# Two-layer vision transformer with mixture-of-experts and ternary feed-forward

A Trainium2 kernel in raw Bass, and a series of changes to it. Each change is traced through the code, then its result is given.

The kernel runs 32 images in 11 groups of three through two transformer layers: stage A is attention plus top-two expert routing, and stage B is attention plus a feed-forward with ternary weights. Each engine has its own instruction stream. After a first `stage_a(0)` the tensor, scalar and vector streams run `both(a, b)`, which interleaves stage A of group a with stage B of group a - 1, and they finish with `stage_b(NG - 1)`. Stage A cycles through three PSUM banks in the order of `A_SLOTS` and stage B through five in the order of `B_SLOTS`; `claim` makes the tensor engine wait until the previous occupant of a bank has been drained. Other ordering between engines comes from counting semaphores, such as `full` and `drained`, whose targets grow with the group number.

## The inputs

The reference program's inputs, by name, type and shape:

~~~text
x: float32 [32, 3, 96, 96]
L0_tok_W: float32 [256, 768]
L0_tok_b: float32 [256]
L0_tok_cls_token: float32 [1, 1, 256]
L0_tok_pos_embedding: float32 [1, 37, 256]
L0_attn_q_heads: float32 [256, 256]
L0_attn_k_heads: float32 [256, 256]
L0_attn_v_heads: float32 [256, 256]
L0_attn_output_proj: float32 [256, 256]
L0_ffn_Wr: float32 [8, 256]
L0_ffn_We: float32 [8, 256, 256]
L1_attn_w_q: float32 [16, 64, 256]
L1_attn_w_k: float32 [16, 64, 256]
L1_attn_w_v: float32 [16, 64, 256]
L1_attn_w_o: float32 [1024, 256]
L1_ffn_w_gate: float32 [1024, 256]
L1_ffn_w_up: float32 [1024, 256]
L1_ffn_w_down: float32 [256, 1024]
~~~

## The kernel

This version passes the check below. Parts that the changes do not touch are left out, as marked.

~~~python
from contextlib import ExitStack
import numpy as np
import concourse.bass as bass
from concourse import mybir
F32 = mybir.dt.float32
F32R = mybir.dt.float32r
BF16 = mybir.dt.bfloat16
U32 = mybir.dt.uint32
ALU = mybir.AluOpType
ACT = mybir.ActivationFunctionType
AX = mybir.AxisListType
B, SIDE, PATCH, CH = 32, 96, 16, 3
PER_SIDE = SIDE // PATCH
S = PER_SIDE * PER_SIDE + 1
D = 256
PD = CH * PATCH * PATCH
IMG = 3
GT = IMG * S
NG = -(-B // IMG)
KP = PD // 128
KD = D // 128
H = 16
QUADS = 4
# ... lines 24 to 26 left out
KO = W1 // 128
E = 8
CAP = int(S * 2 / E * 1.5) + 1
FF = 1024
KF = FF // 128
EPS = 1e-5
MASKED = -1e30
ROUND = 1.5 * 2.0 ** 23
def fillings(kind, numbers, ahead=0):
    return [(kind, u, ahead) for u in numbers]
A_SLOTS = (fillings("s0", (2, 3)) + fillings("p0", range(QUADS)) + fillings("o0", (0,)) + fillings("t0", (0,))
           + fillings("y0", (0,)) + fillings("h1t", (0,)) + fillings("tok", (0,), 1) + fillings("logit", (0,))
           + fillings("moe", (0,)) + fillings("place", (0,)) + fillings("moe", (1, 2, 3)) + fillings("qk0", (0,), 1)
           + fillings("v0", (0,), 1) + fillings("s0", (0, 1), 1))
B_SLOTS = (fillings("qk1", (3,)) + fillings("v1", (0,)) + fillings("s1", range(QUADS)) + fillings("v1", (1,))
# ... lines 42 to 44 left out
A_BANKS, B_BANKS = 3, 5
assert len(A_SLOTS) % A_BANKS == 0 and len(B_SLOTS) % B_BANKS == 0
KINDS = list(dict.fromkeys(k for k, _, _ in A_SLOTS + B_SLOTS))
FILLS = {k: [x for x, _, _ in A_SLOTS + B_SLOTS].count(k) for k in KINDS}
def vit_tower(nc, xp, consts, pos, cls, tokb, tokw, qk0w, v0w, o0w, wr, we, qk1w, v1w, o1w, wg, wu, wd, out):
    ctx = ExitStack()
    with ctx:
        def sb(name, shape, dt=F32):
            return ctx.enter_context(nc.sbuf_tensor(name, shape, dt))
        def sem(name):
            return ctx.enter_context(nc.semaphore(name))
# ... lines 56 to 179 left out
        banks = [ctx.enter_context(nc.psum_tensor(f"bank{i}", [128, 512], F32)) for i in range(8)]
        full = {k: sem("full_" + k) for k in KINDS}
        drained = {k: sem("drained_" + k) for k in KINDS if k not in ("s0", "s1", "y0", "gu")}
        w_in = {k: sem("in_" + k) for k in
                ["const", "tok", "l0", "wr", "we", "qk1", "v1", "o1", "gate", "up", "down"]}
        part_hi, part_lo = sem("part_hi"), sem("part_lo")
        h1t_parts, h2t_parts, t1_hi = sem("h1t_parts"), sem("h2t_parts"), sem("t1_hi")
# ... lines 187 to 191 left out
        winv_ready, gu_sq_ready, gu_size_ready = sem("winv_ready"), sem("gu_sq_ready"), sem("gu_size_ready")
        wclip, wround, wq_ready = sem("wclip"), sem("wround"), sem("wq_ready")
        wsum_full = sem("wsum_full")
        nmax_ready = [sem("nmax0_ready"), sem("nmax1_ready")]
# ... lines 196 to 219 left out
        def drained_when(kind, u, g):
# ... lines 221 to 228 left out
            return drained[kind], FILLS[kind] * g + u + 1
        def claim(pe, stage, kind, u, g):
            slots, n = (A_SLOTS, A_BANKS) if stage == "A" else (B_SLOTS, B_BANKS)
            at = [x[:2] for x in slots].index((kind, u))
            turn = g - slots[at][2]
            while True:
                at -= n
                if at < 0:
                    at, turn = at + len(slots), turn - 1
                k, v, ahead = slots[at]
                if not isinstance(g, int):
                    pe.wait_ge(*drained_when(k, v, turn + ahead))
                elif turn + ahead >= NG:
                    continue
                elif turn + ahead >= 0:
                    pe.wait_ge(*drained_when(k, v, turn + ahead))
                return bank_of(stage, kind, u)
# ... lines 246 to 249 left out
        def _(sp):
            sp.dma_start(cst[:, :], consts).then_inc(w_in["const"], 16)
            sp.dma_start(pos_t[:, :, :], pos).then_inc(w_in["const"], 16)
            sp.dma_start(cls_t[:, :], cls).then_inc(w_in["const"], 16)
            sp.dma_start(tokb_t[:, :], tokb).then_inc(w_in["const"], 16)
            sp.dma_start(tokw_t[:, :, :], tokw).then_inc(w_in["tok"], 16)
            sp.dma_start(x_in[:, :, :], xp[0]).then_inc(x_ready, 16)
            sp.dma_start(qk0w_t[:, :, :], qk0w).then_inc(w_in["l0"], 16)
            sp.dma_start(v0w_t[:, :, :], v0w).then_inc(w_in["l0"], 16)
            sp.dma_start(o0w_t[:, :, :], o0w).then_inc(w_in["l0"], 16)
            sp.dma_start(wr_t[:, :, :], wr).then_inc(w_in["wr"], 16)
            sp.dma_start(we_raw, we).then_inc(w_in["we"], 16)
            sp.wait_ge(full["tok"], 1)
            sp.dma_start(x_in[:, :, :], xp[1]).then_inc(x_ready, 16)
            sp.dma_start(gate_raw, wg).then_inc(w_in["gate"], 16)
            sp.dma_start(v1w_raw, v1w).then_inc(w_in["v1"], 16)
            sp.dma_start(o1w_raw, o1w).then_inc(w_in["o1"], 16)
            sp.dma_start(qk1w_t[:, :, :], qk1w).then_inc(w_in["qk1"], 16)
            sp.wait_ge(part_lo, 2)
            sp.dma_start(up_raw, wu).then_inc(w_in["up"], 16)
            sp.wait_ge(part_lo, 6)
            sp.dma_start(down_raw, wd).then_inc(w_in["down"], 16)
            def store(g):
                sp.wait_ge(out_ready, g + 1)
                sp.dma_start(out[g], res[:, :]).then_inc(out_done, 16)
            with sp.Fori(1, NG - 1) as g:
                sp.wait_ge(full["tok"], g + 1)
                sp.dma_start(x_in[:, :, :], xp[g + 1]).then_inc(x_ready, 16)
                store(g - 1)
            store(NG - 2)
            store(NG - 1)
            sp.wait_ge(out_done, 16 * NG)
        @block.tensor
        def _(pe):
            def mm(o, l, r, first=True, last=True):
                return nc.tensor.matmul(o, l, r, start=first, stop=last)
            def mm_parts(o, l_hi, l_lo, r_hi, r_lo, first, last):
                mm(o, l_hi, r_hi, first, False)
                mm(o, l_hi, r_lo, False, False)
                return mm(o, l_lo, r_hi, False, last)
            def embed(g, halves=(0, 1)):
                if halves[0] == 0:
                    claim(pe, "A", "tok", 0, g)
                    pe.wait_ge(x_ready, 16 * g + 16)
                ps = bank_of("A", "tok")
                for m in halves:
                    for k in range(KP):
                        last = mm(ps[:, m * GT:(m + 1) * GT], tokw_t[:, k, m * 128:(m + 1) * 128], x_in[:, k, :],
                                  k == 0, k == KP - 1)
                if halves[-1] == KD - 1:
                    last.then_inc(full["tok"], 1)
            def project0(g, blocks=range(4)):
                if blocks[0] == 0:
                    claim(pe, "A", "qk0", 0, g)
                    pe.wait_ge(drained["tok"], g + 1)
                ps = bank_of("A", "qk0")
                for m in blocks:
                    for k in range(KD):
                        last = mm(ps[:, m * GT:(m + 1) * GT], qk0w_t[:, k, m * 128:(m + 1) * 128], h0t[:, k, :],
                                  k == 0, k == KD - 1)
                if blocks[-1] == 3:
                    last.then_inc(full["qk0"], 1)
            def values0(g):
                ps = claim(pe, "A", "v0", 0, g)
                for k in range(KD):
                    last = mm(ps[0:GT, 0:D], h0t[:, k, :], v0w_t[:, k, :], k == 0, k == KD - 1)
                last.then_inc(full["v0"], 1)
            def mask(ps):
                mm(ps[0:GT, 0:4 * GT], ident_b[0:GT, 0:GT], mask_b[:, :, :], True, False)
            def scores0(g, j):
                ps = claim(pe, "A", "s0", j, g)
                if j == 0:
                    pe.wait_ge(drained["qk0"], g + 1)
                mask(ps)
                for i in range(4):
                    r = slice(32 * j, 32 * j + 32)
                    last = mm(ps[0:GT, i * GT:(i + 1) * GT], q0[r, i % 2, i // 2, :], k0[r, i // 2, :], False, i == 3)
                last.then_inc(full["s0"], 1)
            def flip_probs(g, layer, j):
                ps = claim(pe, "AB"[layer], f"p{layer}", j, g)
                pe.wait_ge(probs[layer], QUADS * g + j + 1)
                src = (p0, p1)[layer]
                for i in range(4):
                    last = nc.tensor.transpose(ps[0:GT, i * GT:(i + 1) * GT], src[:, 4 * j + i, :], ident[0:GT, 0:GT])
                last.then_inc(full[f"p{layer}"], 1)
            def mix0(g, j):
                if j == 0:
                    claim(pe, "A", "o0", 0, g)
                    pe.wait_ge(drained["v0"], g + 1)
                ps = bank_of("A", "o0")
                pe.wait_ge(drained["p0"], QUADS * g + j + 1)
                for h in range(4 * j, 4 * j + 4):
                    last = mm(ps[0:GT, h * (D0 + 1):(h + 1) * (D0 + 1)], p0t[:, h, :], v0[:, h, :])
                if j == QUADS - 1:
                    last.then_inc(full["o0"], 1)
            def out0_flip(g):
                ps = claim(pe, "A", "t0", 0, g)
                pe.wait_ge(drained["o0"], g + 1)
                for k in range(KD):
                    last = nc.tensor.transpose(ps[:, k * GT:(k + 1) * GT], o0[:, k * 128:(k + 1) * 128], ident[0:GT, 0:GT])
                last.then_inc(full["t0"], 1)
            def out0(g):
                ps = claim(pe, "A", "y0", 0, g)
                pe.wait_ge(drained["t0"], g + 1)
                for k in range(KD):
                    mm(ps[0:GT, 0:D], o0t[:, k, :], o0w_t[:, k, :], k == 0, False)
                for k in range(KD):
                    last = mm(ps[0:GT, k * 128:(k + 1) * 128], h0t[:, k, :], ident, False, k == KD - 1)
                last.then_inc(full["y0"], 1)
            def h1_flip(g):
                ps = claim(pe, "A", "h1t", 0, g)
                pe.wait_ge(h1_ready, g + 1)
                for k in range(KD):
                    last = nc.tensor.transpose(ps[:, k * GT:(k + 1) * GT], h1[:, k * 128:(k + 1) * 128], ident[0:GT, 0:GT])
                last.then_inc(full["h1t"], 1)
            def route(g):
                ps = claim(pe, "A", "logit", 0, g)
                pe.wait_ge(drained["h1t"], g + 1)
                for k in range(KD):
                    last = mm(ps[0:GT, 0:E], h1t[:, k, :], wr_t[:, k, :], k == 0, k == KD - 1)
                last.then_inc(full["logit"], 1)
            def experts(g, u):
                ps = claim(pe, "A", "moe", u, g)
                if u == 0:
                    pe.wait_ge(h1t_parts, g + 1)
                c = slice(u * 512, (u + 1) * 512)
                for k in range(KD):
                    last = mm_parts(ps[0:GT, :], h1t_hi[:, k, :], h1t_lo[:, k, :], we_hi[:, k, c], we_lo[:, k, c],
                                    k == 0, k == KD - 1)
                last.then_inc(full["moe"], 1)
            def places(g):
                ps = claim(pe, "A", "place", 0, g)
                pe.wait_ge(chosen_ready, g + 1)
                mm(ps[0:GT, 0:E], before_b[:, :], chosen[:, :]).then_inc(full["place"], 1)
            def h2_flip(g):
                ps = claim(pe, "B", "h2t", 0, g)
                pe.wait_ge(h2_ready, g + 1)
                for k in range(KD):
                    last = nc.tensor.transpose(ps[:, k * GT:(k + 1) * GT], h2[:, k * 128:(k + 1) * 128], ident[0:GT, 0:GT])
                last.then_inc(full["h2t"], 1)
            def project1(g, u):
                ps = claim(pe, "B", "qk1", u, g)
                if u == 0:
                    pe.wait_ge(drained["h2t"], g + 1)
# ... lines 394 to 397 left out
                last.then_inc(full["qk1"], 1)
            def values1(g, u):
                ps = claim(pe, "B", "v1", u, g)
                if u == 0:
                    pe.wait_ge(h2t_parts, g + 1)
                c = slice(u * 512, (u + 1) * 512)
                for k in range(KD):
                    last = mm_parts(ps[0:GT, :], h2t_hi[:, k, :], h2t_lo[:, k, :], v1w_hi[:, k, c], v1w_lo[:, k, c],
                                    k == 0, k == KD - 1)
                last.then_inc(full["v1"], 1)
            def scores1(g, j):
                ps = claim(pe, "B", "s1", j, g)
                pe.wait_ge(drained["qk1"], 4 * g + 2 * (j // 2) + 2)
                mask(ps)
# ... lines 412 to 416 left out
            def mix1(g, j):
                ps = claim(pe, "B", "o1", j, g)
                if j == 0:
                    pe.wait_ge(drained["v1"], 2 * g + 2)
# ... lines 421 to 425 left out
            def out1_flip(g, u):
                ps = claim(pe, "B", "t1", u, g)
                pe.wait_ge(drained["o1"], QUADS * g + 2 * u + 2)
                for i in range(4):
                    c = (4 * u + i) * 128
                    last = nc.tensor.transpose(ps[:, i * GT:(i + 1) * GT], o1[:, c:c + 128], ident[0:GT, 0:GT])
                last.then_inc(full["t1"], 1)
            def out1(g, half):
                ps = claim(pe, "B", "y1", 0, g) if half == 0 else bank_of("B", "y1")
                pe.wait_ge(drained["t1"], 2 * g + half + 1)
                for k in range(4 * half, 4 * half + 4):
                    last = mm_parts(ps[0:GT, 0:D], o1t_hi[:, k, :], o1t_lo[:, k, :], o1w_hi[:, k, :], o1w_lo[:, k, :],
                                    k == 0, k == KO - 1)
                if half:
                    last.then_inc(full["y1"], 1)
            def xq_flip(g):
                ps = claim(pe, "B", "xqt", 0, g)[:, :].bitcast(BF16)
                pe.wait_ge(xq_ready, g + 1)
                for k in range(KD):
                    last = nc.tensor.transpose(ps[:, k * 112:k * 112 + GT], xq[:, k * 128:(k + 1) * 128], ident_b[0:GT, 0:GT])
                last.then_inc(full["xqt"], 1)
            def gate_up(g, u):
                ps = claim(pe, "B", "gu", u, g)
                if u == 0:
                    pe.wait_ge(drained["xqt"], g + 1)
                    pe.wait_ge(wq_ready, 3)
                w = (gate_q, up_q)[u % 2]
                for k in range(KD):
                    last = mm(ps[0:GT, :], xqt[:, k, :], w[:, k, (u // 2) * 512:(u // 2) * 512 + 512], k == 0, k == KD - 1)
                last.then_inc(full["gu"], 1)
            def hq_flip(g, u):
                ps = claim(pe, "B", "hqt", u, g)[:, :].bitcast(BF16)
                pe.wait_ge(hq_ready, 2 * g + u + 1)
                for i in range(4):
# ... lines 460 to 462 left out
            def down(g):
                ps = claim(pe, "B", "down", 0, g)
                pe.wait_ge(drained["hqt"], 2 * g + 2)
                for k in range(KF):
# ... lines 467 to 471 left out
            def stage_a(g):
                embed(g)
                pe.wait_ge(w_in["l0"], 48)
                project0(g)
                values0(g)
                pe.wait_ge(tables_ready, 6)
                for j in range(QUADS):
                    scores0(g, j)
                for j in range(QUADS):
                    flip_probs(g, 0, j)
                for j in range(QUADS):
                    mix0(g, j)
                out0_flip(g)
                out0(g)
                sum_sizes(0, 2)
                h1_flip(g)
                embed(g + 1)
                pe.wait_ge(w_in["wr"], 16)
                route(g)
                pe.wait_ge(part_lo, 4)
                experts(g, 0)
                places(g)
                experts(g, 1)
                experts(g, 2)
                experts(g, 3)
                project0(g + 1)
                values0(g + 1)
                scores0(g + 1, 0)
                scores0(g + 1, 1)
                h2_flip(g)
                sum_sizes(2, 1)
                pe.wait_ge(w_in["qk1"], 16)
                for u in range(3):
                    project1(g, u)
            def stage_b(g):
                project1(g, 3)
                values1(g, 0)
                for j in range(QUADS):
                    scores1(g, j)
                values1(g, 1)
                for j in range(QUADS):
                    flip_probs(g, 1, j)
                mix1(g, 0)
                mix1(g, 1)
                out1_flip(g, 0)
                mix1(g, 2)
                mix1(g, 3)
                out1(g, 0)
                out1_flip(g, 1)
                out1(g, 1)
                xq_flip(g)
                for u in range(4):
                    gate_up(g, u)
                for u in range(2):
                    hq_flip(g, u)
                down(g)
            def both(a, b, more=True):
                scores0(a, 2)
                scores0(a, 3)
                project1(b, 3)
                flip_probs(a, 0, 0)
                values1(b, 0)
                flip_probs(a, 0, 1)
                for j in range(QUADS):
                    scores1(b, j)
                    if j < 2:
                        flip_probs(a, 0, 2 + j)
                    if j == 3:
                        values1(b, 1)
                    mix0(a, j)
                for j in range(QUADS):
                    flip_probs(b, 1, j)
                out0_flip(a)
                mix1(b, 0)
                mix1(b, 1)
                out0(a)
                out1_flip(b, 0)
                mix1(b, 2)
                mix1(b, 3)
                out1(b, 0)
                out1_flip(b, 1)
                h1_flip(a)
                if more:
                    embed(a + 1, (0,))
                route(a)
                if more:
                    embed(a + 1, (1,))
                experts(a, 0)
                places(a)
                out1(b, 1)
                experts(a, 1)
                experts(a, 2)
                experts(a, 3)
                if more:
                    project0(a + 1, (0, 1))
                xq_flip(b)
                if more:
                    project0(a + 1, (2, 3))
                for u in range(4):
                    gate_up(b, u)
                if more:
                    values0(a + 1)
                    scores0(a + 1, 0)
                h2_flip(a)
                if more:
                    scores0(a + 1, 1)
                project1(a, 0)
                project1(a, 1)
                hq_flip(b, 0)
                hq_flip(b, 1)
                project1(a, 2)
                down(b)
            pe.wait_ge(w_in["const"], 64)
            pe.wait_ge(w_in["tok"], 16)
            stage_a(0)
            pe.wait_ge(part_lo, 6)
            pe.wait_ge(wmean_ready, 2)
            both(1, 0)
            with pe.Fori(2, NG - 1) as g:
                both(g, g - 1)
            both(NG - 1, NG - 2, more=False)
            stage_b(NG - 1)
        @block.scalar
        def _(act):
            def copy(o, i, scale=1.0):
                return nc.scalar.activation(o, i, ACT.Copy, scale=scale)
            def rows(ps, n):
                return ps[:, 0:n * GT].rearrange("p (k t) -> p k t", k=n)
            def keep_qk0(g):
                act.wait_ge(full["qk0"], g + 1)
                ps = rows(bank_of("A", "qk0"), 4)
                for par in range(2):
                    nc.scalar.activation(q0[:, par, :, :], ps[:, 0:2, :], ACT.Copy, scale=parity[:, par:par + 1])
                copy(k0[:, :, :], ps[:, 2:4, :]).then_inc(drained["qk0"], 1)
            def keep_v0(g):
                act.wait_ge(full["v0"], g + 1)
                ps = bank_of("A", "v0")
                copy(v0[:, :, 0:D0], ps[0:GT, 0:D].rearrange("p (h d) -> p h d", h=H)).then_inc(drained["v0"], 1)
            def exponentials(g, layer, j):
                act.wait_ge(shifted[layer], QUADS * g + j + 1)
                p = (p0, p1)[layer][:, 4 * j:4 * j + 4, :]
                nc.scalar.activation(p, p, ACT.Exp).then_inc(probs[layer], 1)
            def keep_flipped(g, layer, j):
                act.wait_ge(full[f"p{layer}"], QUADS * g + j + 1)
                ps = bank_of("AB"[layer], f"p{layer}", j)
                copy((p0t, p1t)[layer][:, 4 * j:4 * j + 4, :], rows(ps, 4)[0:GT]).then_inc(drained[f"p{layer}"], 1)
# ... lines 618 to 667 left out
            def stage_a(g):
                keep_qk0(g)
                keep_v0(g)
                act.wait_ge(w_in["we"], 16)
                for j in range(QUADS):
                    exponentials(g, 0, j)
                    weight_hi(we_part[0], we_raw, slice(1024 * j, 1024 * j + 1024))
                for j in range(QUADS):
                    keep_flipped(g, 0, j)
                act.wait_ge(w_in["v1"], 16)
                weight_hi(v1w_part[0], v1w_raw, slice(0, 2048))
                keep_o0t(g)
                act.wait_ge(w_in["o1"], 16)
                weight_hi(o1w_part[0], o1w_raw, slice(0, 2048))
                keep_flipped_rows(g, "A", "h1t", h1t[:, :, :], h1t_hi[:, :, :])
                ternary_round(0)
                gap_exp(g)
                ternary_round(1)
                keep_qk0(g + 1)
                keep_v0(g + 1)
                keep_flipped_rows(g, "B", "h2t", h2t[:, :, :], h2t_hi[:, :, :])
                act.wait_ge(part_lo, 5)
                for u in range(3):
                    keep_qk1(g, u)
                exponentials(g + 1, 0, 0)
                exponentials(g + 1, 0, 1)
                ternary_round(2)
            def stage_b(g):
# ... lines 696 to 710 left out
                keep_hqt(g, 1)
            def both(a, b, more=True):
                exponentials(a, 0, 2)
                keep_qk1(b, 3)
                keep_flipped(a, 0, 0)
                exponentials(a, 0, 3)
                keep_flipped(a, 0, 1)
                keep_v1(b, 0)
                for j in range(QUADS):
                    if j < 2:
                        keep_flipped(a, 0, 2 + j)
                    exponentials(b, 1, j)
                keep_v1(b, 1)
                for j in range(QUADS):
                    keep_flipped(b, 1, j)
                keep_o0t(a)
                keep_o1t_hi(b, 0)
                keep_o1t_hi(b, 1)
                keep_flipped_rows(a, "A", "h1t", h1t[:, :, :], h1t_hi[:, :, :])
                gap_exp(a)
                round_x(b)
                keep_xqt(b)
                if more:
                    keep_qk0(a + 1)
                relu_gate(b, 0)
                relu_gate(b, 1)
                if more:
                    keep_v0(a + 1)
                keep_flipped_rows(a, "B", "h2t", h2t[:, :, :], h2t_hi[:, :, :])
                round_h1(b)
                keep_qk1(a, 0)
                keep_qk1(a, 1)
                keep_hqt(b, 0)
                keep_hqt(b, 1)
                keep_qk1(a, 2)
                if more:
                    exponentials(a + 1, 0, 0)
                    exponentials(a + 1, 0, 1)
# ... lines 749 to 752 left out
            with act.Fori(2, NG - 1) as g:
                both(g, g - 1)
            both(NG - 1, NG - 2, more=False)
            stage_b(NG - 1)
        @block.vector
        def _(dve):
            def keep_h0t(g):
                dve.wait_ge(full["tok"], g + 1)
                ps = bank_of("A", "tok")[:, 0:KD * GT].rearrange("p (k i s) -> p k i s", k=KD, i=IMG)
                for k in range(KD):
                    last = nc.vector.tensor_tensor(h0t[:, k, :].rearrange("p (i s) -> p i s", i=IMG), ps[:, k],
                                                   pos_t[:, k:k + 1, :].to_broadcast([128, IMG, S]), ALU.add)
                last.then_inc(drained["tok"], 1)
            def shift(g, layer, j):
                dve.wait_ge(full[f"s{layer}"], QUADS * g + j + 1)
# ... lines 768 to 794 left out
            def o1t_low(g, u):
                dve.wait_ge(t1_hi, 2 * g + u + 1)
                c = slice(4 * u, 4 * u + 4)
                ps = bank_of("B", "t1", u)[:, 0:4 * GT].rearrange("p (k t) -> p k t", k=4)
                nc.vector.tensor_tensor(o1t_lo[:, c, :], ps, o1t_hi[:, c, :].bitcast(F32), ALU.subtract).then_inc(drained["t1"], 1)
# ... lines 800 to 805 left out
            def norm0_back(g):
                standardise(g, 0, h1[:, :], bank_of("A", "y0")[0:GT, 0:D]).then_inc(h1_ready, 1)
            def choose(g):
                dve.wait_ge(full["logit"], g + 1)
                dve.nop(nofuse=True)
                lg = bank_of("A", "logit")[0:GT, 0:E]
                nc.vector.max(top[:, :], lg).then_inc(top_ready, 1)
                dve.wait_ge(top_ready, g + 1)
                dve.nop(nofuse=True)
                nc.vector.max_index(top_at[:, :], top[:, :], lg).then_inc(drained["logit"], 1)
                nc.vector.tensor_tensor(gap[:, :], top[:, 1:2], top[:, 0:1], ALU.subtract).then_inc(gap_ready, 1)
                dve.wait_ge(drained["logit"], g + 1)
                nc.vector.tensor_copy(top_atf[:, :], top_at[:, 0:2]).then_inc(atf_ready, 1)
                dve.wait_ge(atf_ready, g + 1)
                nc.vector.tensor_scalar(first[:, :], iota, top_atf[:, 0:1], None, ALU.is_equal).then_inc(onehot_ready, 1)
                nc.vector.tensor_scalar(second[:, :], iota, top_atf[:, 1:2], None, ALU.is_equal).then_inc(onehot_ready, 1)
                dve.wait_ge(onehot_ready, 2 * g + 2)
                nc.vector.tensor_tensor(chosen[:, :], first[:, :], second[:, :], ALU.add).then_inc(chosen_ready, 1)
            def gate_sum(g):
                dve.wait_ge(egap_ready, g + 1)
                nc.vector.tensor_scalar(esum[:, :], egap[:, :], 1.0, None, ALU.add).then_inc(esum_ready, 1)
                nc.vector.scalar_tensor_tensor(gate1[:, :], second[:, :], egap[:, :], first[:, :], ALU.mult, ALU.add).then_inc(gate1_ready, 1)
            def gate_share(g):
                dve.wait_ge(esum_ready, g + 1)
                nc.vector.reciprocal(share[:, :], esum[:, :]).then_inc(share_ready, 1)
            def gate_softmax(g):
                dve.wait_ge(share_ready, g + 1)
                dve.wait_ge(gate1_ready, g + 1)
                nc.vector.tensor_scalar(gate2[:, :], gate1[:, :], share[:, :], None, ALU.mult).then_inc(gate2_ready, 1)
            def gate_keep(g):
                dve.wait_ge(full["place"], g + 1)
                dve.wait_ge(gate2_ready, g + 1)
                nc.vector.scalar_tensor_tensor(gates[:, :], bank_of("A", "place")[0:GT, 0:E], float(CAP), gate2[:, :],
                                               ALU.is_lt, ALU.mult).then_inc(drained["place"], 1)
            def add_experts(g, u):
                dve.wait_ge(full["moe"], 4 * g + u + 1)
                if u == 0:
                    dve.wait_ge(drained["place"], g + 1)
                ps = bank_of("A", "moe", u)
                for i in range(2):
                    e = 2 * u + i
                    if e > 0:
                        dve.wait_ge(drained["moe"], E * g + e)
                    nc.vector.scalar_tensor_tensor(acc[:, :], ps[0:GT, i * D:(i + 1) * D], gates[:, e:e + 1],
                                                   (h1 if e == 0 else acc)[:, :], ALU.mult, ALU.add).then_inc(drained["moe"], 1)
            def norm1_front(g):
                dve.wait_ge(drained["moe"], E * g + E)
                variance(g, 1, acc[:, :])
            def norm1_back(g):
                standardise(g, 1, h2[:, :], acc[:, :]).then_inc(h2_ready, 1)
            def norm2_front(g):
                dve.wait_ge(full["y1"], g + 1)
                nc.vector.tensor_tensor(z1[:, :], bank_of("B", "y1")[0:GT, 0:D], h2[:, :], ALU.add).then_inc(drained["y1"], 1)
                dve.wait_ge(drained["y1"], g + 1)
                variance(g, 2, z1[:, :])
            def norm2_back(g):
                standardise(g, 2, h3[:, :], z1[:, :]).then_inc(h3_ready, 1)
            def x_max(g):
                dve.wait_ge(h3_ready, g + 1)
                nc.vector.tensor_reduce(xmax[:, :], h3[:, :], AX.X, ALU.max, apply_absolute_value=True).then_inc(xmax_ready, 1)
            def x_step(g):
                dve.wait_ge(xmax_ready, g + 1)
                nc.vector.tensor_scalar(xstep[:, :], xmax[:, :], EPS, 1.0 / 127.0, ALU.max, ALU.mult).then_inc(xstep_ready, 1)
            def x_scale(g):
                dve.wait_ge(xstep_ready, g + 1)
                nc.vector.reciprocal(xscale[:, :], xstep[:, :]).then_inc(xscale_ready, 1)
            def x_quantised(g):
                dve.wait_ge(xr_ready, g + 1)
                nc.vector.tensor_scalar(xq[:, :], xr[:, :], ROUND, 127.0, ALU.subtract, ALU.min).then_inc(xq_ready, 1)
            def h_step(g):
                nc.vector.tensor_tensor(xstep2[:, :], xstep[:, :], xstep[:, :], ALU.mult).then_inc(xstep2_ready, 1)
                dve.wait_ge(xstep2_ready, g + 1)
                nc.vector.scalar_tensor_tensor(hstep[:, :], xstep2[:, :], xstep[:, :], gu_size[0:GT, :], ALU.mult, ALU.mult).then_inc(hstep_ready, 1)
# ... lines 879 to 918 left out
            def stage_a(g):
                keep_h0t(g)
                for j in range(QUADS):
                    shift(g, 0, j)
                    weight_lo(j + 1, we_part, we_raw, slice(1024 * j, 1024 * j + 1024))
                ternary_sum(0, "gate")
                ternary_sum(1, "up")
                normalise(g, 0, 0, H, D0, o0[:, :])
                norm0_front(g)
                ternary_sizes(0, 2)
                norm0_back(g)
                weight_lo(5, v1w_part, v1w_raw, slice(0, 2048))
                weight_lo(6, o1w_part, o1w_raw, slice(0, 2048))
                dve.wait_ge(part_lo, 5)
                nc.vector.memset(v1[:, :, D1:D1 + 1], 1.0)
                choose(g)
                gate_sum(g)
                gate_share(g)
                gate_softmax(g)
                keep_h0t(g + 1)
                gate_keep(g)
                ternary_keep(0)
                for u in range(4):
                    add_experts(g, u)
                norm1_front(g)
                norm1_back(g)
                ternary_sum(2, "down")
                shift(g + 1, 0, 0)
                shift(g + 1, 0, 1)
                ternary_keep(1)
                ternary_sizes(2, 1)
            def stage_b(g):
                for j in range(QUADS):
                    shift(g, 1, j)
                for j in range(2):
                    normalise(g, 1, j, 4, D1, o1[:, 256 * j:256 * j + 256])
                o1t_low(g, 0)
                for j in range(2, QUADS):
                    normalise(g, 1, j, 4, D1, o1[:, 256 * j:256 * j + 256])
                o1t_low(g, 1)
                norm2_front(g)
                norm2_back(g)
                x_max(g)
                x_step(g)
                x_scale(g)
                x_quantised(g)
                h_step(g)
                h_least(g)
                hidden(g, 0)
                h_size0(g)
                hidden(g, 1)
                h_scale(g)
                round_h0(g)
                y_step(g)
                quantise_h(g, 0)
                quantise_h(g, 1)
                norm3(g)
            def both(a, b, more=True):
                for j in range(2, QUADS):
                    shift(a, 0, j)
                for j in range(QUADS):
                    shift(b, 1, j)
                normalise(a, 0, 0, H, D0, o0[:, :])
                for j in range(2):
                    normalise(b, 1, j, 4, D1, o1[:, 256 * j:256 * j + 256])
                norm0_front(a)
                o1t_low(b, 0)
                for j in range(2, 4):
                    normalise(b, 1, j, 4, D1, o1[:, 256 * j:256 * j + 256])
                norm0_back(a)
                o1t_low(b, 1)
                choose(a)
                gate_sum(a)
                gate_share(a)
                gate_softmax(a)
                if more:
                    keep_h0t(a + 1)
                gate_keep(a)
                add_experts(a, 0)
                norm2_front(b)
                add_experts(a, 1)
                norm2_back(b)
                x_max(b)
                x_step(b)
                x_scale(b)
                x_quantised(b)
                add_experts(a, 2)
                h_step(b)
                h_least(b)
                add_experts(a, 3)
                norm1_front(a)
                norm1_back(a)
                hidden(b, 0)
                h_size0(b)
                hidden(b, 1)
                h_scale(b)
                round_h0(b)
                quantise_h(b, 0)
                quantise_h(b, 1)
                y_step(b)
                if more:
                    shift(a + 1, 0, 0)
                    shift(a + 1, 0, 1)
                norm3(b)
            def ternary_sum(i, name):
                dve.wait_ge(w_in[name], 16)
                nc.vector.tensor_reduce(wabs[:, i:i + 1], ff_raw[i], AX.X, ALU.add, apply_absolute_value=True).then_inc(wabs_ready, 1)
            def ternary_sizes(i, n):
                c = slice(i, i + n)
                dve.wait_ge(wsum_full, 1 + i // 2)
                nc.vector.tensor_scalar(wmean[:, c], bank_of("B", "s1")[:, c], 1.0 / (D * FF), EPS, ALU.mult, ALU.max).then_inc(wmean_ready, 1)
                dve.wait_ge(wmean_ready, 1 + i // 2)
                nc.vector.reciprocal(winv[:, c], wmean[:, c]).then_inc(winv_ready, 1)
                if i == 0:
                    nc.vector.tensor_tensor(gu_sq[:, :], wmean[:, 0:1], wmean[:, 0:1], ALU.mult).then_inc(gu_sq_ready, 1)
                    dve.wait_ge(gu_sq_ready, 1)
                    nc.vector.tensor_tensor(gu_size[:, :], gu_sq[:, :], wmean[:, 1:2], ALU.mult).then_inc(gu_size_ready, 1)
            def ternary_keep(i):
                dve.wait_ge(wround, i + 1)
                nc.vector.tensor_scalar(ff_raw[i], ff_raw[i], ROUND + 1.0, ROUND - 1.0, ALU.min, ALU.max).then_inc(wclip, 1)
                dve.wait_ge(wclip, i + 1)
                nc.vector.tensor_scalar(wq[:, i, :], ff_raw[i], ROUND, None, ALU.subtract).then_inc(wq_ready, 1)
            dve.wait_ge(w_in["const"], 64)
            for k in range(KD):
                nc.vector.tensor_scalar(pos_t[:, k, 1:S], pos_t[:, k, 1:S], tokb_t[:, k:k + 1], None, ALU.add).then_inc(posb_sum, 1)
                nc.vector.tensor_scalar(pos_t[:, k, 0:1], pos_t[:, k, 0:1], cls_t[:, k:k + 1], None, ALU.add).then_inc(posb_sum, 1)
            nc.vector.tensor_copy(ident_b[:, :], ident).then_inc(tables_ready, 1)
            nc.vector.tensor_copy(mask_b[:, :, :], mask_f.unsqueeze(1).to_broadcast([GT, 4, GT])).then_inc(tables_ready, 1)
            nc.vector.tensor_copy(before_b[:, :], before_f).then_inc(tables_ready, 1)
            nc.vector.memset(eps_t[:, :], EPS).then_inc(tables_ready, 1)
            nc.vector.memset(magic_t[:, :], ROUND).then_inc(tables_ready, 1)
            nc.vector.memset(mhalf[:, :], -0.5).then_inc(tables_ready, 1)
            nc.vector.memset(v0[:, :, D0:D0 + 1], 1.0)
            nc.vector.memset(ones[:, :], 1.0)
            dve.wait_ge(posb_sum, 2 * KD)
            stage_a(0)
            dve.wait_ge(gu_size_ready, 1)
            ternary_keep(2)
            dve.wait_ge(wq_ready, 3)
            both(1, 0)
            with dve.Fori(2, NG - 1) as g:
                both(g, g - 1)
            both(NG - 1, NG - 2, more=False)
            stage_b(NG - 1)
        @block.gpsimd
        def _(pool):
            def deviation(g, i):
                pool.wait_ge(ln_var[i], g + 1)
                pool.nop(nofuse=True)
                nc.gpsimd.tensor_scalar(lnv[:, i:i + 1], mv[:, i, 1:2], EPS, None, ALU.add).then_inc(ln_log[i], 1)
                pool.wait_ge(ln_log[i], g + 1)
                nc.gpsimd.tensor_tensor(rstd[:, i:i + 1], lnv[:, i:i + 1], mhalf[0:GT, :], ALU.pow).then_inc(ln_rstd[i], 1)
            def low_part(g, kind, lo, hi, whole, ready):
                pool.wait_ge(drained[kind], g + 1)
                nc.gpsimd.tensor_tensor(lo[:, :, :], whole[:, :, :], hi[:, :, :].bitcast(F32), ALU.subtract).then_inc(ready, 1)
            def turn(a, b):
                deviation(a, 0)
                low_part(a, "h1t", h1t_lo, h1t_hi, h1t, h1t_parts)
                if b is not None:
                    deviation(b, 2)
                deviation(a, 1)
                low_part(a, "h2t", h2t_lo, h2t_hi, h2t, h2t_parts)
                if b is not None:
                    deviation(b, 3)
            pool.wait_ge(tables_ready, 6)
            turn(0, None)
            with pool.Fori(1, NG) as g:
                turn(g, g - 1)
            deviation(NG - 1, 2)
            deviation(NG - 1, 3)
_ORDER = ["xp", "consts", "pos", "cls", "tokb", "tokw", "qk0w", "v0w", "o0w", "wr", "we", "qk1w", "v1w", "o1w", "wg", "wu", "wd"]
def kernel(**inputs):
    import concourse.bacc as _bacc
    from concourse.bass_utils import run_bass_kernel_spmd as _run
    a = {k: np.asarray(v) for k, v in inputs.items()}
    def rows(w, k):
        return np.ascontiguousarray(w.reshape(k, 128, -1).transpose(1, 0, 2))
    patches = a["x"].reshape(B, CH, PER_SIDE, PATCH, PER_SIDE, PATCH).transpose(0, 2, 4, 1, 3, 5).reshape(B, S - 1, PD)
    xs = np.zeros((NG * IMG, S, PD), patches.dtype)
    xs[:B, 1:] = patches
    xp = xs.reshape(NG, GT, KP, 128).transpose(0, 3, 2, 1)
    t = np.arange(GT)
    same = t[:, None] // S == t[None, :] // S
    consts = np.zeros((128, 128 + 2 * GT + 2 + E), np.float32)
    consts[:, 0:128] = np.eye(128)
    consts[:GT, 128:128 + GT] = np.where(same & (t[None, :] <= t[:, None]), 0.0, MASKED)
    consts[:GT, 128 + GT:128 + 2 * GT] = same & (t[:, None] < t[None, :])
# ... lines 1106 to 1110 left out
    cols0 = np.concatenate([np.arange(h * D0, (h + 1) * D0) for h in heads0])
    qk0 = np.concatenate([a["L0_attn_q_heads"].T[:, cols0], a["L0_attn_k_heads"].T[:, cols0]], 1)
    def pair(w, half):
        w = w.transpose(2, 0, 1)
# ... lines 1115 to 1118 left out
    data = {
# ... lines 1120 to 1123 left out
        "tokw": rows(a["L0_tok_W"].T, KP),
        "qk0w": rows(qk0, KD),
        "v0w": rows(a["L0_attn_v_heads"].T, KD),
        "o0w": rows(a["L0_attn_output_proj"].T, KD),
# ... lines 1128 to 1138 left out
    for name in _ORDER:
        v = np.ascontiguousarray(data[name])
        arrays[f"in_{name}"] = v
        args.append(nc.dram_tensor(f"in_{name}", v.shape, mybir.dt.from_np(v.dtype), kind="ExternalInput").ap())
    out = nc.dram_tensor("tokens_out", (NG, GT, D), F32, kind="ExternalOutput").ap()
# ... lines 1144 to 1147 left out
~~~

## The check

Each version is built for the chip and then run in the instruction-level simulator with its race detector on. The run must end, and the outputs must be finite and agree with the reference within bounds. A version can fail by a data race (a PSUM bank conflict among them), a semaphore race, a deadlock, NaN or inf, wrong values, a read of memory that it has not written, or a refusal by the build. The simulator fills memory that was never written with NaN and refuses most reads of bytes that still belong to an earlier tile.

## Change 1, to the kernel above

~~~diff
--- before.py
+++ after.py
@@ -298,17 +298,14 @@
                                   k == 0, k == KP - 1)
                 if halves[-1] == KD - 1:
                     last.then_inc(full["tok"], 1)
-            def project0(g, blocks=range(4)):
-                if blocks[0] == 0:
-                    claim(pe, "A", "qk0", 0, g)
-                    pe.wait_ge(drained["tok"], g + 1)
-                ps = bank_of("A", "qk0")
-                for m in blocks:
+            def project0(g):
+                ps = claim(pe, "A", "qk0", 0, g)
+                pe.wait_ge(drained["tok"], g + 1)
+                for m in range(4):
                     for k in range(KD):
                         last = mm(ps[:, m * GT:(m + 1) * GT], qk0w_t[:, k, m * 128:(m + 1) * 128], h0t[:, k, :],
                                   k == 0, k == KD - 1)
-                if blocks[-1] == 3:
-                    last.then_inc(full["qk0"], 1)
+                last.then_inc(full["qk0"], 1)
             def values0(g):
                 ps = claim(pe, "A", "v0", 0, g)
                 for k in range(KD):
@@ -554,19 +551,17 @@
                 if more:
                     embed(a + 1, (0,))
                 route(a)
+                out1(b, 1)
                 if more:
                     embed(a + 1, (1,))
                 experts(a, 0)
                 places(a)
-                out1(b, 1)
                 experts(a, 1)
                 experts(a, 2)
+                xq_flip(b)
                 experts(a, 3)
                 if more:
-                    project0(a + 1, (0, 1))
-                xq_flip(b)
-                if more:
-                    project0(a + 1, (2, 3))
+                    project0(a + 1)
                 for u in range(4):
                     gate_up(b, u)
                 if more:
@@ -988,23 +983,23 @@
                 norm0_back(a)
                 o1t_low(b, 1)
                 choose(a)
+                norm2_front(b)
                 gate_sum(a)
                 gate_share(a)
                 gate_softmax(a)
                 if more:
                     keep_h0t(a + 1)
-                gate_keep(a)
-                add_experts(a, 0)
-                norm2_front(b)
-                add_experts(a, 1)
                 norm2_back(b)
                 x_max(b)
+                gate_keep(a)
                 x_step(b)
                 x_scale(b)
+                add_experts(a, 0)
                 x_quantised(b)
-                add_experts(a, 2)
                 h_step(b)
                 h_least(b)
+                add_experts(a, 1)
+                add_experts(a, 2)
                 add_experts(a, 3)
                 norm1_front(a)
                 norm1_back(a)
~~~

The change makes project0 one undivided call, moves out1(b, 1) and xq_flip(b) earlier among the tensor engine's calls in both, and reorders norm2_front(b) through add_experts on the vector engine. Two things are to be checked: whether full["y1"] can reach norm2_front(b)'s count before anything later on the vector engine is needed, and whether xq_ready can reach xq_flip(b)'s count before experts(a, 3) is issued.

`out1(b, 1)` raises `full["y1"]` once `drained["t1"]` is 2b + 2, and `o1t_low(b, 1)` supplies the second increment. It takes `bank_of("B", "y1")` without a claim. In front of it on the tensor engine, `h1_flip(a)` needs `norm0_back(a)` and `route(a)` needs `drained["h1t"]` from the scalar engine. On the vector queue `norm0_back(a)`, `o1t_low(b, 1)` and `choose(a)` precede `norm2_front(b)`, and `choose(a)` waits for `route(a)`. Count b + 1 therefore needs no vector work behind `norm2_front(b)`.

`x_quantised(b)` raises `xq_ready` from behind `gate_keep(a)` and `add_experts(a, 0)`, which need `places(a)` and `experts(a, 0)`, both ahead of `xq_flip(b)`. In `A_SLOTS`, three banks apart, `moe` 1 (slot 14) follows `logit` (11), `moe` 2 (15) follows `moe` 0 (12), and `place` (13) follows `tok` (10), which `claim` passes over for the last group. Their drains are `choose(a)`, `add_experts(a, 0)` and `keep_h0t(a + 1)`, all ahead of `x_quantised(b)`. On gpsimd `deviation(b, 2)` precedes `deviation(a, 1)`. Nothing here waits for `experts(a, 3)`. Behind `xq_flip(b)`, `experts(a, 3)` and `project0(a + 1)` claim the banks of `place` and `moe` 1, drained by `gate_keep(a)` and `add_experts(a, 1)`, which wait for `places(a)` and `experts(a, 1)`.

Verdict: it passes the check.

Result: the version passed the check.

## Change 2, on top of change 1

This one passes the check and is taken as given; a later change starts from it.

~~~diff
--- before.py
+++ after.py
@@ -533,9 +533,8 @@
                     scores1(b, j)
                     if j < 2:
                         flip_probs(a, 0, 2 + j)
-                    if j == 3:
-                        values1(b, 1)
                     mix0(a, j)
+                values1(b, 1)
                 for j in range(QUADS):
                     flip_probs(b, 1, j)
                 out0_flip(a)
@@ -1049,7 +1048,6 @@
             stage_a(0)
             dve.wait_ge(gu_size_ready, 1)
             ternary_keep(2)
-            dve.wait_ge(wq_ready, 3)
             both(1, 0)
             with dve.Fori(2, NG - 1) as g:
                 both(g, g - 1)
~~~

## Change 3, on top of change 2

~~~diff
--- before.py
+++ after.py
@@ -982,7 +982,6 @@
                 norm0_back(a)
                 o1t_low(b, 1)
                 choose(a)
-                norm2_front(b)
                 gate_sum(a)
                 gate_share(a)
                 gate_softmax(a)
@@ -1048,6 +1047,7 @@
             stage_a(0)
             dve.wait_ge(gu_size_ready, 1)
             ternary_keep(2)
+            dve.wait_ge(wq_ready, 3)
             both(1, 0)
             with dve.Fori(2, NG - 1) as g:
                 both(g, g - 1)
~~~

The change removes the call norm2_front(b) from the vector engine's both and puts a wait for wq_ready to reach 3 before both(1, 0). Two things are to be checked: whether z1, ln_var[2] and drained["y1"] are still produced for every b that norm2_back(b), deviation(b, 2) and the claims rely on, and whether wq_ready reaches 3 from instructions ahead of the new wait.

`norm2_front(g)` writes `z1`, raises `drained["y1"]` and calls `variance(g, 2, z1[:, :])`, the step whose result `deviation(g, 2)` awaits in `ln_var[2]`. With NG = 11, `both` serves b = 0 to 9 and now lacks that call, while `norm2_back(b)` remains. The one call left is in `stage_b(NG - 1)`, behind every `both` on the vector queue, so ten groups get none of the three.

`ternary_keep(0)` and `ternary_keep(1)` run in `stage_a(0)` and `ternary_keep(2)` stands ahead of the new wait. Each adds one to `wq_ready`, which reaches 3, and the queue enters `both(1, 0)`.

In `turn(1, 0)` gpsimd stops in `deviation(0, 2)`: `ln_var[2]` is 0 and 1 is wanted. The vector engine stops in `norm2_back(0)`, which needs those statistics. Behind it lie `x_scale(0)`, so the scalar engine's `round_x(0)` lacks `xscale_ready`, and `add_experts(1, 0)`, so the claim of `experts(1, 2)` holds the tensor engine. `norm2_front(10)` lies behind `norm2_back(0)` in the same queue, which closes the circle.

Verdict: it deadlocks.

Result: the version deadlocked.

~~~text
DeadlockException: Deadlock detected!
simulate(): machine quiescent with 29 timeline(s) still parked — deadlock:
  core 0 I-1721: parked on SemWait { wait: SyncWait { sync_type: semaphore, id: 216, ant_name: Some("xscale_ready"), wait_mode: sem_ge_imm, wait_value: Some(1), wait_reg: None }, receive_overhead_ns: 8 }
  core 0 I-1723: parked on DeviceAcquire { device: Engine { engine: Activation, component: WAIT_STAGE }, role: OTHER, parts: DeviceParts { mask: 65535, mode: 0 } }
  core 0 I-1725: parked on DeviceAcquire { device: Engine { engine: Activation, component: WAIT_STAGE }, role: OTHER, parts: DeviceParts { mask: 65535, mode: 0 } }
  core 0 I-1726: parked on DeviceAcquire { device: Engine { engine: Activation, component: WAIT_STAGE }, role: OTHER, parts: DeviceParts { mask: 65535, mode: 0 } }
[cut]
~~~

## Change 4, to the kernel above

~~~diff
--- before.py
+++ after.py
@@ -307,8 +307,7 @@
                     for k in range(KD):
                         last = mm(ps[:, m * GT:(m + 1) * GT], qk0w_t[:, k, m * 128:(m + 1) * 128], h0t[:, k, :],
                                   k == 0, k == KD - 1)
-                if blocks[-1] == 3:
-                    last.then_inc(full["qk0"], 1)
+                last.then_inc(full["qk0"], 1)
             def values0(g):
                 ps = claim(pe, "A", "v0", 0, g)
                 for k in range(KD):
@@ -536,9 +535,8 @@
                     scores1(b, j)
                     if j < 2:
                         flip_probs(a, 0, 2 + j)
-                    if j == 3:
-                        values1(b, 1)
                     mix0(a, j)
+                values1(b, 1)
                 for j in range(QUADS):
                     flip_probs(b, 1, j)
                 out0_flip(a)
@@ -554,19 +552,17 @@
                 if more:
                     embed(a + 1, (0,))
                 route(a)
+                out1(b, 1)
                 if more:
                     embed(a + 1, (1,))
                 experts(a, 0)
                 places(a)
-                out1(b, 1)
                 experts(a, 1)
                 experts(a, 2)
+                xq_flip(b)
                 experts(a, 3)
                 if more:
-                    project0(a + 1, (0, 1))
-                xq_flip(b)
-                if more:
-                    project0(a + 1, (2, 3))
+                    project0(a + 1)
                 for u in range(4):
                     gate_up(b, u)
                 if more:
@@ -988,23 +984,23 @@
                 norm0_back(a)
                 o1t_low(b, 1)
                 choose(a)
+                norm2_front(b)
                 gate_sum(a)
                 gate_share(a)
                 gate_softmax(a)
                 if more:
                     keep_h0t(a + 1)
-                gate_keep(a)
-                add_experts(a, 0)
-                norm2_front(b)
-                add_experts(a, 1)
                 norm2_back(b)
                 x_max(b)
+                gate_keep(a)
                 x_step(b)
                 x_scale(b)
+                add_experts(a, 0)
                 x_quantised(b)
-                add_experts(a, 2)
                 h_step(b)
                 h_least(b)
+                add_experts(a, 1)
+                add_experts(a, 2)
                 add_experts(a, 3)
                 norm1_front(a)
                 norm1_back(a)
~~~

The change increments full["qk0"] on every project0 call, issues project0(a + 1) whole, moves values1(b, 1), out1(b, 1) and xq_flip(b), and reorders norm2_front(b) through add_experts. Two things are to be checked: whether full["qk0"] rises exactly once per group with the blocks parameter kept, and whether the new tensor and vector orders let out1(b, 1), xq_flip(b) and experts(a, 3) complete without a cycle.

`blocks` keeps its default `range(4)`, and every call, `project0(g)` and `project0(g + 1)` in `stage_a` and `project0(a + 1)` in `both`, leaves it so. `blocks[0] == 0` claims each time, and `last` is the matmul of m = 3, k = 1. Groups 0 and 1 come from `stage_a(0)` and 2 to 10 from `both`: 11 increments, one per group. The Trainium skill's TensorE page says that matmuls complete in program order, so each count covers all eight matmuls.

`mix0(a, 3)`, now ahead of `values1(b, 1)`, needs `keep_flipped(a, 0, 3)`, which the scalar engine issues before `keep_v1(b, 1)`; `exponentials(b, 1, 3)` there needs `shift(b, 1, 3)`, fed by `scores1(b, 3)`, also earlier. `out1(b, 1)` waits for `o1t_low(b, 1)`, ahead of `norm2_front(b)`. `xq_flip(b)` needs `x_quantised(b)`, behind `gate_keep(a)` and `add_experts(a, 0)`, which `places(a)` and `experts(a, 0)` already feed. `experts(a, 3)`, slot 16, follows `place`, slot 13, drained by `gate_keep(a)`. `experts(a, 1)` and `experts(a, 2)`, ahead of `xq_flip(b)`, follow `logit` and `moe` 0, drained by `choose(a)` and `add_experts(a, 0)`, and `project0(a + 1)` follows `moe` 1, drained by `add_experts(a, 1)`. None of these waits needs work queued behind the waiting call.

Verdict: it passes the check.

Result: the version passed the check.
